# A change to a kernel

A Trainium2 kernel in raw Bass. Each change is traced through the code before it is run; then its result is given, and at the end why.

## The inputs

The reference program's inputs, by name, type and shape:

~~~text
L0_attn_a_x: float32 [2, 1024, 128]
L0_attn_a_lnq_s: float32 [128]
L0_attn_a_lnq_b: float32 [128]
L0_attn_a_Wq: float32 [128, 1024]
L0_attn_a_bq: float32 [1024]
L0_attn_a_lnk_s: float32 [128]
L0_attn_a_lnk_b: float32 [128]
L0_attn_a_Wk: float32 [128, 1024]
L0_attn_a_bk: float32 [1024]
L0_attn_a_lnv_s: float32 [128]
L0_attn_a_lnv_b: float32 [128]
L0_attn_a_Wv: float32 [128, 1024]
L0_attn_a_bv: float32 [1024]
L0_attn_a_Wo: float32 [1024, 128]
L0_attn_a_bo: float32 [128]
L0_attn_a_lnm_s: float32 [128]
L0_attn_a_lnm_b: float32 [128]
L0_attn_a_W1: float32 [128, 256]
L0_attn_a_b1: float32 [256]
L0_attn_a_W2: float32 [256, 128]
L0_attn_a_b2: float32 [128]
L0_attn_b_W_Q: float32 [16, 64, 128]
L0_attn_b_b_Q: float32 [16, 64]
L0_attn_b_W_K: float32 [16, 64, 128]
L0_attn_b_b_K: float32 [16, 64]
L0_attn_b_W_V: float32 [16, 64, 128]
L0_attn_b_b_V: float32 [16, 64]
L0_attn_b_W_O: float32 [16, 128, 64]
L0_attn_b_b_O: float32 [128]
L0_ffn_gate_w: float32 [128, 8]
L0_ffn_gate_b: float32 [8]
L0_ffn_w1: float32 [8, 128, 512]
L0_ffn_b1: float32 [8, 512]
L0_ffn_w2: float32 [8, 512, 128]
L0_ffn_b2: float32 [8, 128]
L0_ffn_ws1: float32 [128, 512]
L0_ffn_bs1: float32 [512]
L0_ffn_ws2: float32 [512, 128]
L0_ffn_bs2: float32 [128]
~~~

## The kernel

This version passes the check below. Parts that the changes do not touch are left out, as marked.

~~~python
from contextlib import ExitStack
import concourse.bass as bass
from concourse import mybir
F32 = mybir.dt.float32
F16 = mybir.dt.float16
U32 = mybir.dt.uint32
ALU = mybir.AluOpType
ACT = mybir.ActivationFunctionType
AX = mybir.AxisListType
P = 128
B, S, D = 2, 1024, 128
TOK = B * S
NT = TOK // P
NG = TOK // 512
H, HD = 16, 64
PAIRS = H // 2
NIT = PAIRS * B
KT = S // P
NC = S // 512
U = NC * KT
E, HID = 8, 512
NE = E + 1
HT = HID // P
WS = 64.0
EPS = 1e-5
MASK = -999.0
SCALE_A = float(D) ** -0.5
SCALE_B = float(HD) ** -0.5
QB, KB, KA, QA = range(4)
QH, KL, KH, QL = range(4)
NM = KT * 2
M_STEPS = {3: 1, 4: 1, 5: 1, 6: 2, 7: 1, 8: 2, 9: 1, 10: 1, 11: 1, 12: 1, 13: 1, 14: 2, 15: 1}
M_STEPS_FIRST = {7: 1, 8: 2, 9: 2, 10: 2, 11: 2, 12: 2, 13: 2, 14: 2, 15: 1}
def extras(u, first, last):
    out = []
    lead = 4 if first else 0
    if first and u < 4:
        out += [("N", NM // 2 + 2 * u), ("N", NM // 2 + 2 * u + 1)]
    if not last:
        if u == lead:
            out.append(("Q", 0))
        if u == lead + 1:
            out.append(("K", 0))
        if u == lead + 2:
            out.append(("V", 0))
    if not first:
        if u == 2:
            out.append(("L", 1))
        if u == 7:
            out.append(("Y", 1))
    if u == (5 if first else 3):
        out.append(("T", 1))
    if u == 10:
        out.append(("L", 0))
    if not last:
        steps = M_STEPS_FIRST if first else M_STEPS
        done = sum(n for v, n in steps.items() if v < u)
        out += [("M", done + i) for i in range(steps.get(u, 0))]
        if u == (13 if first else 10):
            out.append(("T", 0))
    if 2 <= u < 6 and not first:
        out.append(("R", 4 + u - 2))
    if 10 <= u < 14:
        out.append(("R", u - 10))
    if u == U - 1:
        out.append(("Y", 0))
    return out
PROLOGUE = [("Q", 0), ("K", 0), ("V", 0)] + [("M", i) for i in range(NM // 2)] + [("T", 0)]
def ring_of(first, last):
    return [x for u in range(U) for x in extras(u, first, last) if x[0] not in "LR"]
PRO = len(PROLOGUE)
R0 = len(ring_of(True, False))
R1 = len(ring_of(False, False))
def at(n, value):
    return isinstance(n, int) and n == value
def ring_base(n, first):
    return PRO if first else n * R1 + (PRO + R0 - R1)
def build(nc, t, out):
    with ExitStack() as ctx:
        def sb(name, shape, dt):
            return ctx.enter_context(nc.sbuf_tensor(name, shape, dt))
        def sem(name):
            return ctx.enter_context(nc.semaphore(name))
        ps = ctx.enter_context(nc.psum_tensor("ps", [P, 8, 512], F32))
        x = sb("x", [P, NT, D], F32)
        xn = sb("xn", [P, NT, D], F32)
        xs = [sb(f"xs{v}", [P, 2, TOK], F16) for v in range(3)]
        xT32 = xs[1][:].rearrange("p a n -> p (a n)").bitcast(F32)
# ... lines 89 to 105 left out
        ln_sb = sb("ln_sb", [P, 4, 2], F32)
# ... lines 107 to 117 left out
        heads = [sb(f"heads{b}", [P, 2, 4, S], F16) for b in range(2)]
# ... lines 119 to 129 left out
        now_b1 = sb("now_b1", [P, HT], F32)
# ... lines 131 to 158 left out
        pt_flat = pt[:].rearrange("p a b n -> p (a b n)")
        tmp_tok = pt_flat[:, 0:NT * D].rearrange("p (t d) -> p t d", t=NT)
        tmp_m = xs[2][:].rearrange("p a n -> p (a n)").bitcast(F32).rearrange("p (t d) -> p t d", t=NT)
        h1T = heads[0][:].rearrange("p a b n -> p (a b n)").bitcast(F32).rearrange("p (i n) -> p i n", i=2)
        h32 = pt_flat.rearrange("p (r n) -> p r n", r=8)
        hsplit = [heads[b][:].rearrange("p a b n -> p (a b n)")[:, 0:2 * HT * 512]
                  .rearrange("p (s i n) -> p s i n", s=2, i=HT) for b in range(2)]
        loads = {}
# ... lines 167 to 178 left out
        rows_ready = sem("rows_ready")
        class Norm:
            STEPS = 14
            def __init__(self, name, src, dst, before, twice=None):
                self.src, self.dst, self.before, self.twice = src, dst, before, twice
                self.stats = sem(name + "_norm_stats")
                self.root = sem(name + "_norm_root")
                self.done = sem(name + "_norm_done")
                if twice is not None:
                    self.var2 = sem(name + "_norm_var2")
                    self.root2 = sem(name + "_norm_root2")
                    self.done2 = sem(name + "_norm_done2")
            def out(self):
                return self.dst if self.twice is None else self.twice
            def tile_done(self, i):
                return (self.done if self.twice is None else self.done2), 5 * (i // 4) + i % 4 + 2
            def dve_stats(self, e, g):
                e.wait_ge(*self.before[g])
                for i in range(4 * g, 4 * g + 4):
                    nc.vector.bn_stats(st[:, i, :], self.src[:, i, :]).then_inc(self.stats, 1)
                e.wait_ge(self.stats, 9 * g + 4)
                for i in range(4 * g, 4 * g + 4):
                    nc.vector.bn_aggr(mv[:, i, :], st[:, i, :]).then_inc(self.stats, 1)
                e.wait_ge(self.stats, 9 * g + 8)
                r = slice(4 * g, 4 * g + 4)
                nc.vector.tensor_scalar(var[:, r], mv[:, r, 1], EPS, None, ALU.add).then_inc(self.stats, 1)
            def act_root(self, e, g):
                e.wait_ge(self.stats, 9 * g + 9)
                nc.scalar.activation(std[:, 4 * g:4 * g + 4], var[:, 4 * g:4 * g + 4], ACT.Sqrt).then_inc(self.root, 1)
            def dve_norm(self, e, g):
                e.wait_ge(self.root, g + 1)
                nc.vector.reciprocal(rstd[:, 4 * g:4 * g + 4], std[:, 4 * g:4 * g + 4]).then_inc(self.done, 1)
                e.wait_ge(self.done, 5 * g + 1)
                for i in range(4 * g, 4 * g + 4):
                    nc.vector.tensor_scalar(self.dst[:, i, :], self.src[:, i, :], mv[:, i, 0:1], rstd[:, i:i + 1],
                                            ALU.subtract, ALU.mult).then_inc(self.done, 1)
# ... lines 215 to 232 left out
        class Turn:
            def __init__(self, name, norm, variants, banks, free=None):
                self.norm, self.variants, self.banks = norm, variants, banks
                self.free = free or {}
                self.n = len(variants)
                self.full = sem(name + "_turned")
                self.hi = sem(name + "_high")
                self.f32 = sem(name + "_affine")
                self.lo = sem(name + "_low")
                self.split = any(v[3] is not None for v in variants)
# ... lines 243 to 249 left out
            def pe(self, e, g):
                if g in self.free:
                    e.wait_ge(*self.free[g])
                if g >= 2 and self.banks[g] == self.banks[g - 2]:
                    e.wait_ge(self.f32, (g - 1) * self.n)
                for i in range(4):
                    e.wait_ge(*self.norm.tile_done(4 * g + i))
                    last = nc.tensor.transpose(ps[:, self.banks[g], P * i:P * i + P], self.norm.out()[:, 4 * g + i, :], ident[:])
                last.then_inc(self.full, 1)
            def act(self, e, g):
                e.wait_ge(self.full, g + 1)
                for v, (scale, offset, out32, split) in enumerate(self.variants):
                    q = g * self.n + v
                    if split is not None:
                        nc.scalar.activation(split[:, 0, 512 * g:512 * g + 512], ps[:, self.banks[g], :], ACT.Identity,
                                             bias=offset, scale=scale).then_inc(self.hi, 1)
                    if out32 is None and q >= 4:
                        e.wait_ge(self.lo, q - 3)
                    nc.scalar.activation(self.out32(g, v), ps[:, self.banks[g], :], ACT.Identity,
                                         bias=offset, scale=scale).then_inc(self.f32, 1)
            def dve(self, e, g):
                for v, (_, _, _, split) in enumerate(self.variants):
                    q = g * self.n + v
                    hi, lo = (split[:, k, 512 * g:512 * g + 512] for k in range(2))
                    e.wait_ge(self.hi, q + 1)
                    e.wait_ge(self.f32, q + 1)
                    nc.vector.tensor_tensor(lo, self.out32(g, v), hi, ALU.subtract).then_inc(self.lo, 1)
        class Attention:
            def __init__(self, name, scale, masked, xq, xk, xv, y, turn, w_sem, wo_sem):
                self.scale, self.masked, self.x3, self.y, self.turn = scale, masked, (xq, xk, xv), y, turn
                self.beside = {}
                self.w_sem, self.wo_sem = w_sem, wo_sem
                def s(what):
                    return sem(f"{name}_{what}")
                self.wsplit_hi = s("w_high")
                self.wsplit_lo = s("w_low")
                self.y_init = s("y_init")
                self.ring_full = s("ring_full")
                self.f_ready = s("f_ready")
                self.hi_ready = s("hi_ready")
                self.lo_ready = s("lo_ready")
                self.v_ready = s("v_ready")
                self.max_ready = s("max_ready")
                self.mtmp_ready = s("mtmp_ready")
                self.mneg_ready = s("mneg_ready")
                self.mrow_ready = s("mrow_ready")
                self.assembled = s("assembled")
                self.max_rows = [s(f"max_rows{c}") for c in range(NC)]
                self.scores = s("scores")
                self.probs = s("probs")
                self.pv = s("pv")
                self.summed = s("summed")
                self.o_copied = s("o_copied")
                self.sums = s("sums")
                self.rec_ready = s("rec_ready")
                self.att_ready = s("att_ready")
                self.y_added = s("y_added")
# ... lines 307 to 324 left out
            def pe(self, e):
                e.wait_ge(*self.turn.ready(1))
                e.wait_ge(self.wsplit_lo, 3)
                uses = PROLOGUE
                for k, use in enumerate(uses):
                    if k >= 2:
                        e.wait_ge(*self.freed(uses[k - 2], -1))
                    self.pe_use(e, use, -1, 0, 1, k)
                self.turn.pe(e, 2)
                self.turn.pe(e, 3)
                e.wait_ge(self.turn.f32, 3 * self.turn.n)
                self.pe_iteration(e, 0, 0, 0, True, False)
                with e.Fori(0, NIT // 2 - 1) as j:
                    self.pe_iteration(e, 2 * j + 1, j, 1, False, False)
                    self.pe_iteration(e, 2 * j + 2, j + 1, 0, False, False)
                self.pe_iteration(e, NIT - 1, PAIRS - 1, 1, False, True)
                self.pe_pv(e, NIT - 1, 1, U - 1)
            def pe_last_sums(self, e):
                self.pe_sums(e, NIT, 1)
            def pe_last_y(self, e):
                self.pe_y(e, NIT, 1, ps[:, 4:6, :], PAIRS - 1)
            def pe_iteration(self, e, n, p, b, first, last):
                uses = ring_of(first, last)
                before = PROLOGUE if first else ring_of(at(n, 1), False)
# ... lines 349 to 460 left out
            def pe_y(self, e, n, i, slot, p):
                e.wait_ge(self.att_ready, 2 * n + 1 if i == 0 else 2 * n)
                for k in range(4):
                    last = nc.tensor.matmul(slot[:, 0, P * k:P * k + P], att[:, i, P * k:P * k + P],
                                            wo[:, p, :] if isinstance(p, int) else wo[:, bass.ds(p, 1), :].rearrange("p a n -> p (a n)"),
                                            start=True, stop=True)
                last.then_inc(self.ring_full, 1)
# ... lines 468 to 470 left out
            def act(self, e):
                self.act_prologue(e)
                e.wait_ge(self.lo_ready, 2)
                self.turn.act(e, 2)
                self.turn.act(e, 3)
                self.act_iteration(e, 0, 0, 0, True, False)
                with e.Fori(0, NIT // 2 - 1) as j:
                    self.act_iteration(e, 2 * j + 1, j, 1, False, False)
                    self.act_iteration(e, 2 * j + 2, j + 1, 0, False, False)
                self.act_iteration(e, NIT - 1, PAIRS - 1, 1, False, True)
                self.act_copy_o(e, NIT - 1, 1)
# ... lines 482 to 531 left out
            def act_copy_o(self, e, n, c):
# ... lines 533 to 535 left out
                elif not at(n, 0):
                    e.wait_ge(self.att_ready, 2 * n - 1)
                nc.scalar.activation(ou[:, c, :], ps[:, 6, :], ACT.Copy).then_inc(self.o_copied, 1)
            def dve_weights(self, e):
                for i in range(3):
# ... lines 541 to 543 left out
            def dve(self, e):
                for k, use in enumerate(PROLOGUE):
                    self.dve_use(e, use, -1, 0, 1, k, k)
                self.turn.dve(e, 2)
                self.turn.dve(e, 3)
                e.wait_ge(self.wo_sem, 32)
                y = self.y
                nc.vector.tensor_tensor(y[:], y[:], bo[:].rearrange("p (a n) -> p a n", a=1).broadcast_to([P, NT, D]),
                                        ALU.add).then_inc(self.y_init, 1)
                self.dve_iteration(e, 0, 0, 0, True, False)
                with e.Fori(0, NIT // 2 - 1) as j:
                    self.dve_iteration(e, 2 * j + 1, j, 1, False, False)
                    self.dve_iteration(e, 2 * j + 2, j + 1, 0, False, False)
                self.dve_iteration(e, NIT - 1, PAIRS - 1, 1, False, True)
            def dve_last_normalise(self, e):
                for piece in range(4):
                    self.dve_normalise(e, NIT, 1, piece)
            def dve_last_y(self, e):
                self.dve_add_y(e, NIT, 1, 1, ps[:, 4:6, :], NIT * R1 + (PRO + R0 - R1) - self.ahead + 1)
            ahead = R1 - len(ring_of(False, True))
            def raw_weights(self, i):
                return (acc[:, 0].rearrange("p h n -> p (h n)"), acc[:, 1].rearrange("p h n -> p (h n)"),
# ... lines 566 to 628 left out
            def dve_add_y(self, e, n, i, b, slot, full):
                if full is not None:
                    e.wait_ge(self.ring_full, full)
                done = 2 * n if i == 0 else 2 * n - 1
                if at(n, 0) and i == 0:
                    e.wait_ge(self.y_init, 1)
                else:
                    e.wait_ge(self.y_added, done)
                first = b * KT + 4 * i
                ys = self.y[:, first:first + 4, :]
                nc.vector.tensor_tensor(ys, ys, slot[:, 0, :].rearrange("p (t n) -> p t n", t=4), ALU.add)\
                    .then_inc(self.y_added, 1)
            Y_DONE = 2 * NIT
# ... lines 642 to 683 left out
        class Mlp:
            def __init__(self, turn, attn):
                self.turn, self.attn = turn, attn
                self.up = sem("mlp_up")
                self.gelu = sem("mlp_gelu")
                self.down = sem("mlp_down")
                self.x_b2 = sem("mlp_x_b2")
                self.x_h = sem("mlp_x_h")
                self.x_ready = sem("mlp_x_ready")
            def pe_up(self, e, g):
                if g == 0:
                    e.wait_ge(loads["mlp"], 16 * 4)
                e.wait_ge(self.turn.f32, g + 1)
                for i in range(2):
                    k = 2 * g + i
                    if k == 0:
                        e.wait_ge(self.attn.probs, 2 * U * NIT)
                    elif k == 1:
                        e.wait_ge(self.attn.o_copied, 2 * NIT)
                    else:
                        e.wait_ge(self.gelu, k - 1)
                    nc.tensor.matmul(ps[:, 5 + k % 2, :], mw1[:, P * i:P * i + P], xT32[:, 512 * g:512 * g + 512],
                                     start=True, stop=True).then_inc(self.up, 1)
            def pe_down(self, e, g):
                e.wait_ge(self.gelu, 2 * g + 2)
                for k in range(4):
                    for i in range(2):
                        last = nc.tensor.matmul(ps[:, self.turn.banks[g], P * k:P * k + P],
                                                h1T[:, i, 512 * g + P * k:512 * g + P * k + P],
                                                mw2[:, i, :], start=(i == 0), stop=(i == 1))
                last.then_inc(self.down, 1)
            def act(self, e, g):
                for i in range(2):
                    k = 2 * g + i
                    e.wait_ge(self.up, k + 1)
                    nc.scalar.activation(h1T[:, i, 512 * g:512 * g + 512], ps[:, 5 + k % 2, :], ACT.Gelu_apprx_tanh,
                                         bias=mb1[:, i:i + 1]).then_inc(self.gelu, 1)
# ... lines 721 to 724 left out
            def dve_h(self, e, g):
                e.wait_ge(self.x_b2, 1)
                e.wait_ge(self.attn.y_added, 2 * NIT - 3 + g)
                xg = x[:, 4 * g:4 * g + 4, :]
                nc.vector.tensor_tensor(xg, xg, xn[:, 4 * g:4 * g + 4, :], ALU.add).then_inc(self.x_h, 1)
            def dve_down(self, e, g):
                e.wait_ge(self.down, g + 1)
                e.wait_ge(self.x_h, g + 1)
                xg = x[:, 4 * g:4 * g + 4, :]
                nc.vector.tensor_tensor(xg, xg, ps[:, self.turn.banks[g], :].rearrange("p (t n) -> p t n", t=4), ALU.add)\
                    .then_inc(self.x_ready, 1)
        class Moe:
            def __init__(self, name, turn):
                self.turn = turn
                def s(what):
                    return sem(f"{name}_{what}")
                self.logits = s("logits")
                self.gate = s("gate_dve")
                self.gexp = s("gate_exp")
                self.b1_ready = s("b1_ready")
                self.up = s("up")
                self.gelu = s("gelu")
                self.hi = s("high")
                self.lo = s("low")
                self.down = s("down")
                self.combined = s("combined")
            NK = NE * NG
            G_LG, G_MAX = 1, 1 + NT
            G_IDX = 1 + 2 * NT
            G_D = G_IDX + 2
            G_END = G_D + 10
            def pe_gate(self, e):
                e.wait_ge(*self.turn.ready(NG - 1))
                e.wait_ge(small_lo, 2)
                for i in range(NT):
                    o = ps[:, 6, E * i:E * i + E]
                    hi, lo = (xs[0][:, k, P * i:P * i + P] for k in range(2))
                    nc.tensor.matmul(o, hi, gwh[:], start=True, stop=False)
                    nc.tensor.matmul(o, hi, gwl[:], start=False, stop=False)
                    last = nc.tensor.matmul(o, lo, gwh[:], start=False, stop=True)
                last.then_inc(self.logits, 1)
            def pe(self, e, after):
                self.pe_expert(e, 0)
                with e.Fori(1, NE - 1) as ex:
                    self.pe_expert(e, ex)
                for c in range(NG):
                    if c < 3:
                        self.pe_up(e, NE - 1, c + 1, False)
                    self.pe_down(e, NE - 1, c)
                    after(c)
            def pe_expert(self, e, ex):
                for c in range(NG):
                    self.pe_up(e, ex if c < NG - 1 else ex + 1, (c + 1) % NG, False)
                    self.pe_down(e, ex, c)
            def pe_up(self, e, ex, c, start):
                for i in range(HT):
                    if not start:
                        e.wait_ge(self.gelu, 16 * ex + 4 * c + i - 3)
                    if isinstance(ex, int):
                        hi, lo = (w[:, ex, P * i:P * i + P] for w in (w1h, w1l))
                    else:
                        hi, lo = (w[:].rearrange("p e n -> p (e n)")[:, bass.ds(ex * HID + P * i, P)] for w in (w1h, w1l))
                    cols = slice(512 * c, 512 * c + 512)
                    nc.tensor.matmul(ps[:, i, :], hi, xs[0][:, 0, cols], start=True, stop=False)
                    nc.tensor.matmul(ps[:, i, :], hi, xs[0][:, 1, cols], start=False, stop=False)
                    nc.tensor.matmul(ps[:, i, :], lo, xs[0][:, 0, cols], start=False, stop=True).then_inc(self.up, 1)
            def pe_down(self, e, ex, c):
                k = 4 * ex + c
                if not (at(ex, 0) and c < 2):
                    e.wait_ge(self.combined, 4 * k - 4)
                e.wait_ge(self.lo, 4 * k + 4)
                hs = hsplit[c % 2]
                for i in range(4):
                    o = ps[:, 4 + c % 2, P * i:P * i + P]
                    cols = slice(P * i, P * i + P)
                    for q in range(HT):
                        if isinstance(ex, int):
                            hi, lo = (w[:, ex, P * q:P * q + P] for w in (w2h, w2l))
                        else:
                            hi, lo = (w[:].rearrange("p e n -> p (e n)")[:, bass.ds(ex * HID + P * q, P)] for w in (w2h, w2l))
                        nc.tensor.matmul(o, hs[:, 0, q, cols], hi, start=(q == 0), stop=False)
                        nc.tensor.matmul(o, hs[:, 0, q, cols], lo, start=False, stop=False)
                        nc.tensor.matmul(o, hs[:, 1, q, cols], hi, start=False, stop=False)
                    offset = fb2s[:, ex * D:ex * D + D] if isinstance(ex, int) else fb2s[:, bass.ds(ex * D, D)]
                    last = nc.tensor.matmul(o, ones16[:], offset, start=False, stop=True)
                last.then_inc(self.down, 1)
            def act_gate(self, e):
                e.wait_ge(self.gate, self.G_D)
                nc.scalar.activation(ge[:], gd[:], ACT.Exp).then_inc(self.gexp, 1)
            def act(self, e, between, after):
                self.act_chunk(e, 0, 2)
                self.act_chunk(e, 0, 3)
                between()
                with e.Fori(1, NE - 1) as ex:
                    self.act_offsets(e, ex)
                    for c in range(NG):
                        self.act_chunk(e, ex, c)
                self.act_offsets(e, NE - 1)
                for c in range(NG):
                    self.act_chunk(e, NE - 1, c)
                    after(c)
            def act_offsets(self, e, ex):
                if at(ex, 0):
                    nc.scalar.copy(now_b1[:], fb1[:, 0, :]).then_inc(self.b1_ready, 1)
                else:
                    e.wait_ge(self.gelu, 16 * ex)
                    nc.scalar.copy(spare[:, 3:4], spare[:, 0:1])
                    src = fb1[:, ex, :] if isinstance(ex, int) else \
                        fb1[:].rearrange("p e n -> p (e n)")[:, bass.ds(ex * HT, HT)]
                    nc.scalar.copy(now_b1[:], src).then_inc(self.b1_ready, 1)
                e.wait_ge(self.b1_ready, ex + 1)
            def act_chunk(self, e, ex, c):
                for i in range(HT):
                    k = 4 * c + i
                    if not (at(ex, 0) and k < 8):
                        e.wait_ge(self.lo, 16 * ex + k - 7)
                    e.wait_ge(self.up, 16 * ex + k + 1)
                    nc.scalar.activation(h32[:, k % 8, :], ps[:, i, :], ACT.Gelu, bias=now_b1[:, i:i + 1], scale=1.0 / WS)\
                        .then_inc(self.gelu, 1)
            def dve(self, e, between, after):
                self.dve_expert(e, 0)
                between()
                with e.Fori(1, NE - 1) as ex:
                    self.dve_expert(e, ex)
                for c in range(NG):
                    if c < 3:
                        self.dve_split(e, NE - 1, c + 1, False)
                    self.dve_combine(e, NE - 1, c)
                    after(c)
# ... lines 854 to 892 left out
            def dve_expert(self, e, ex):
                for c in range(NG):
                    self.dve_split(e, ex if c < NG - 1 else ex + 1, (c + 1) % NG, False)
                    self.dve_combine(e, ex, c)
            def dve_split(self, e, ex, c, start):
                hs = hsplit[c % 2]
                if not (start or (at(ex, 0) and c < 2)):
                    e.wait_ge(self.down, 4 * ex + c - 1)
                for i in range(HT):
                    n = 16 * ex + 4 * c + i + 1
                    src = h32[:, (4 * c + i) % 8, :]
                    e.wait_ge(self.gelu, n)
                    nc.vector.tensor_copy(hs[:, 0, i, :], src).then_inc(self.hi, 1)
                    e.wait_ge(self.hi, n)
                    nc.vector.tensor_tensor(hs[:, 1, i, :], src, hs[:, 0, i, :], ALU.subtract).then_inc(self.lo, 1)
            def dve_combine(self, e, ex, c):
                k = 4 * ex + c
                e.wait_ge(self.down, k + 1)
                if not (at(ex, 0)):
                    e.wait_ge(self.combined, 4 * (k - 3))
                for i in range(4):
                    tile = 4 * c + i
                    w = combs[:, ex, tile:tile + 1] if isinstance(ex, int) else \
                        combs[:].rearrange("p e t -> p (e t)")[:, bass.ds(ex * NT + tile, 1)]
                    nc.vector.scalar_tensor_tensor(out=x[:, tile, :], in0=ps[:, 4 + c % 2, P * i:P * i + P], scalar=w,
                                                   in1=x[:, tile, :], op0=ALU.mult, op1=ALU.add).then_inc(self.combined, 1)
        norm_a = Norm("a", x, xn, [(loads[f"x{g}"], 16) for g in range(NG)], twice=tmp_tok)
        turn_a = Turn("a", norm_a, [(ln_sb[:, v, 0:1], ln_sb[:, v, 1:2], None, xs[v]) for v in range(3)], [6, 7, 6, 7])
        attn_a = Attention("attn_a", SCALE_A, True, xs[0], xs[1], xs[2], xn, turn_a, loads["wa"], loads["woa"])
        norm_m = Norm("m", xn, tmp_m, [(attn_a.y_added, 2 * NIT - 3 + g) for g in range(NG)])
        turn_m = Turn("m", norm_m, [(ln_sb[:, 3, 0:1], ln_sb[:, 3, 1:2], xT32, None)], [2, 3, 0, 1])
        mlp = Mlp(turn_m, attn_a)
        norm_f1 = Norm("f1", x, xn, [(mlp.x_ready, g + 1) for g in range(NG)])
        turn_f1 = Turn("f1", norm_f1, [(1.0, 0.0, None, xs[0])], [7, 6, 7, 6], free={1: (mlp.gelu, 2 * NG)})
        moe1 = Moe("moe1", turn_f1)
        norm_b = Norm("b", x, xn, [moe1.x_ready(g) for g in range(NG)])
        turn_b = Turn("b", norm_b, [(1.0, 0.0, None, xs[0])], [6, 7, 6, 7])
        attn_b = Attention("attn_b", SCALE_B, False, xs[0], xs[0], xs[0], x, turn_b, loads["wb"], loads["wob"])
        norm_f2 = Norm("f2", x, xn, [(attn_b.y_added, 2 * NIT - 3 + g) for g in range(NG)])
        turn_f2 = Turn("f2", norm_f2, [(1.0, 0.0, None, xs[0])], [5, 6, 5, 6],
                       free={0: (attn_b.probs, 2 * U * NIT), 1: (attn_b.o_copied, 2 * NIT)})
        moe2 = Moe("moe2", turn_f2)
        def nothing(*_):
            pass
        def act_expert_weights(e, ex):
            e.wait_ge(staged[ex % 3], 32 * (ex // 3 + 1))
            nc.scalar.activation(w1h[:, ex, :], stage[:, ex % 3, 0:HID], ACT.Copy, scale=WS).then_inc(w_hi, 1)
            nc.scalar.activation(w2h[:, ex, :], stage[:, ex % 3, HID:2 * HID], ACT.Copy, scale=WS).then_inc(w_hi, 1)
        def dve_expert_weights(e, ex):
            for i, (hi, lo) in enumerate(((w1h, w1l), (w2h, w2l))):
# ... lines 943 to 958 left out
        WEIGHT_STEP = {0: 0, 1: 1, 2: 2, 5: 3, 6: 4, 7: 5, 10: 6, 11: 7, 12: 8}
        for u, ex in WEIGHT_STEP.items():
# ... lines 961 to 1032 left out
        def _(act):
# ... lines 1034 to 1050 left out
            mlp.act(act, 1)
            turn_m.act(act, 2)
            mlp.act(act, 2)
            norm_m.act_root(act, 3)
            norm_f1.act_root(act, 0)
            norm_f1.act_root(act, 1)
            turn_m.act(act, 3)
            mlp.act(act, 3)
            norm_f1.act_root(act, 2)
            turn_f1.act(act, 0)
            turn_f1.act(act, 1)
            norm_f1.act_root(act, 3)
            act.wait_ge(loads["ffn"], 16 * 3)
            moe1.act_offsets(act, 0)
            moe1.act_chunk(act, 0, 0)
            turn_f1.act(act, 2)
            turn_f1.act(act, 3)
            moe1.act_chunk(act, 0, 1)
            moe1.act_gate(act)
            def after(c):
                if c >= 2:
                    norm_b.act_root(act, c - 2)
            moe1.act(act, lambda: attn_b.act_weights(act), after)
            turn_b.act(act, 0)
            turn_b.act(act, 1)
            norm_b.act_root(act, 2)
            norm_b.act_root(act, 3)
            attn_b.act(act)
            turn_f2.act(act, 0)
            turn_f2.act(act, 1)
            norm_f2.act_root(act, 2)
            act.wait_ge(attn_b.summed, 14 * NIT)
            moe2.act_offsets(act, 0)
            moe2.act_chunk(act, 0, 0)
            turn_f2.act(act, 2)
            norm_f2.act_root(act, 3)
            turn_f2.act(act, 3)
            moe2.act_chunk(act, 0, 1)
            moe2.act_gate(act)
            moe2.act(act, nothing, nothing)
        @block.vector
        def _(dve):
# ... lines 1093 to 1102 left out
            attn_a.dve_weights(dve)
            attn_a.dve(dve)
            norm_m.dve_stats(dve, 2)
            mlp.dve_h(dve, 0)
            mlp.dve_h(dve, 1)
            attn_a.dve_last_normalise(dve)
            norm_m.dve_norm(dve, 2)
            mlp.dve_h(dve, 2)
            attn_a.dve_last_y(dve)
            norm_m.dve_stats(dve, 3)
            mlp.dve_h(dve, 3)
            for g in (0, 1):
                mlp.dve_down(dve, g)
                norm_f1.dve_stats(dve, g)
            norm_m.dve_norm(dve, 3)
            norm_f1.dve_norm(dve, 0)
            norm_f1.dve_norm(dve, 1)
            mlp.dve_down(dve, 2)
            norm_f1.dve_stats(dve, 2)
            mlp.dve_down(dve, 3)
            norm_f1.dve_stats(dve, 3)
            norm_f1.dve_norm(dve, 2)
            turn_f1.dve(dve, 0)
            turn_f1.dve(dve, 1)
            norm_f1.dve_norm(dve, 3)
            moe1.dve_split(dve, 0, 0, True)
            turn_f1.dve(dve, 2)
            turn_f1.dve(dve, 3)
            moe1.dve_gate(dve)
            def after(c):
                norm_b.dve_stats(dve, c)
                if c >= 1:
                    norm_b.dve_norm(dve, c - 1)
# ... lines 1136 to 1138 left out
            norm_b.dve_norm(dve, 3)
            attn_b.dve(dve)
            norm_f2.dve_stats(dve, 2)
            turn_f2.dve(dve, 0)
            turn_f2.dve(dve, 1)
            attn_b.dve_last_normalise(dve)
            norm_f2.dve_norm(dve, 2)
            attn_b.dve_last_y(dve)
            norm_f2.dve_stats(dve, 3)
            moe2.dve_split(dve, 0, 0, True)
            norm_f2.dve_norm(dve, 3)
            turn_f2.dve(dve, 2)
            turn_f2.dve(dve, 3)
            moe2.dve_gate(dve)
            moe2.dve(dve, nothing, nothing)
        @block.tensor
        def _(pe):
            pe.wait_ge(loads["const"], 16 * 5)
            pe.wait_ge(const_ready, 3)
            turn_a.pe(pe, 0)
            turn_a.pe(pe, 1)
            pe.wait_ge(rows_ready, 2)
            attn_a.pe(pe)
            turn_m.pe(pe, 0)
            turn_m.pe(pe, 1)
            mlp.pe_up(pe, 0)
            mlp.pe_up(pe, 1)
            attn_a.pe_last_sums(pe)
            turn_m.pe(pe, 2)
            mlp.pe_up(pe, 2)
            mlp.pe_down(pe, 0)
            attn_a.pe_last_y(pe)
            mlp.pe_down(pe, 1)
            mlp.pe_down(pe, 2)
            turn_m.pe(pe, 3)
            mlp.pe_up(pe, 3)
            turn_f1.pe(pe, 0)
            mlp.pe_down(pe, 3)
            turn_f1.pe(pe, 1)
            pe.wait_ge(w_lo, 2 * NE)
            pe.wait_ge(turn_f1.lo, 1)
            moe1.pe_up(pe, 0, 0, True)
            turn_f1.pe(pe, 2)
            turn_f1.pe(pe, 3)
            moe1.pe_gate(pe)
            def after(c):
                if c >= 2:
                    turn_b.pe(pe, c - 2)
            moe1.pe(pe, after)
            pe.wait_ge(rows_ready, 4)
            attn_b.pe(pe)
            turn_f2.pe(pe, 0)
            turn_f2.pe(pe, 1)
            pe.wait_ge(turn_f2.lo, 1)
            pe.wait_ge(attn_b.y_added, 2 * NIT - 1)
            moe2.pe_up(pe, 0, 0, True)
            attn_b.pe_last_sums(pe)
            attn_b.pe_last_y(pe)
            turn_f2.pe(pe, 2)
            turn_f2.pe(pe, 3)
            moe2.pe_gate(pe)
            moe2.pe(pe, nothing)
def kernel(**inputs):
# ... lines 1202 to 1210 left out
    arrays = {
        "x": a["attn_a_x"],
        "ident": np.eye(128, dtype=np.float32), "ident16": np.eye(128, dtype=np.float16),
        "mrows": np.stack([first, last])[None], "iota": np.tile(np.arange(E, dtype=np.float32), (128, 1)),
# ... lines 1215 to 1230 left out
    for name, v in arrays.items():
        v = np.ascontiguousarray(v)
        feeds[f"in_{name}"] = v
        aps[name] = nc.dram_tensor(f"in_{name}", v.shape, _mybir.dt.from_np(v.dtype), kind="ExternalInput").ap()
    out = nc.dram_tensor("out_0", (B, S, D), _mybir.dt.float32, kind="ExternalOutput").ap()
# ... lines 1236 to 1239 left out
~~~

## The check

Each version is built for the chip and then run in the instruction-level simulator with its race detector on. The run must end, and the outputs must be finite and agree with the reference within bounds. A version can fail by a data race, a semaphore race, a deadlock, NaN or inf, wrong values, a read of memory that it has not written, or a refusal by the build. The simulator fills memory that was never written with NaN and refuses most reads of bytes that still belong to an earlier tile.

## Change 1, to the kernel above

~~~diff
--- before.py
+++ after.py
@@ -29,13 +29,14 @@
 QB, KB, KA, QA = range(4)
 QH, KL, KH, QL = range(4)
 NM = KT * 2
+AHEAD = 11
 M_STEPS = {3: 1, 4: 1, 5: 1, 6: 2, 7: 1, 8: 2, 9: 1, 10: 1, 11: 1, 12: 1, 13: 1, 14: 2, 15: 1}
 M_STEPS_FIRST = {7: 1, 8: 2, 9: 2, 10: 2, 11: 2, 12: 2, 13: 2, 14: 2, 15: 1}
 def extras(u, first, last):
     out = []
     lead = 4 if first else 0
     if first and u < 4:
-        out += [("N", NM // 2 + 2 * u), ("N", NM // 2 + 2 * u + 1)]
+        out += [("N", i) for i in ((AHEAD,), (AHEAD + 1,), (AHEAD + 2,), (AHEAD + 3, AHEAD + 4))[u]]
     if not last:
         if u == lead:
             out.append(("Q", 0))
@@ -65,7 +66,8 @@
     if u == U - 1:
         out.append(("Y", 0))
     return out
-PROLOGUE = [("Q", 0), ("K", 0), ("V", 0)] + [("M", i) for i in range(NM // 2)] + [("T", 0)]
+PROLOGUE = [("Q", 0), ("K", 0)] + [("M", i) for i in range(NM // 2)] + [("T", 0), ("V", 0)] + \
+    [("M", i) for i in range(NM // 2, AHEAD)]
 def ring_of(first, last):
     return [x for u in range(U) for x in extras(u, first, last) if x[0] not in "LR"]
 PRO = len(PROLOGUE)
@@ -159,7 +161,7 @@
         pt_flat = pt[:].rearrange("p a b n -> p (a b n)")
         tmp_tok = pt_flat[:, 0:NT * D].rearrange("p (t d) -> p t d", t=NT)
         tmp_m = xs[2][:].rearrange("p a n -> p (a n)").bitcast(F32).rearrange("p (t d) -> p t d", t=NT)
-        h1T = heads[0][:].rearrange("p a b n -> p (a b n)").bitcast(F32).rearrange("p (i n) -> p i n", i=2)
+        h1T = heads[1][:].rearrange("p a b n -> p (a b n)").bitcast(F32).rearrange("p (i n) -> p i n", i=2)
         h32 = pt_flat.rearrange("p (r n) -> p r n", r=8)
         hsplit = [heads[b][:].rearrange("p a b n -> p (a b n)")[:, 0:2 * HT * 512]
                   .rearrange("p (s i n) -> p s i n", s=2, i=HT) for b in range(2)]
@@ -250,8 +252,9 @@
             def pe(self, e, g):
                 if g in self.free:
                     e.wait_ge(*self.free[g])
-                if g >= 2 and self.banks[g] == self.banks[g - 2]:
-                    e.wait_ge(self.f32, (g - 1) * self.n)
+                before = [k for k in range(g) if self.banks[k] == self.banks[g]]
+                if before:
+                    e.wait_ge(self.f32, (before[-1] + 1) * self.n)
                 for i in range(4):
                     e.wait_ge(*self.norm.tile_done(4 * g + i))
                     last = nc.tensor.transpose(ps[:, self.banks[g], P * i:P * i + P], self.norm.out()[:, 4 * g + i, :], ident[:])
@@ -275,7 +278,8 @@
                     e.wait_ge(self.f32, q + 1)
                     nc.vector.tensor_tensor(lo, self.out32(g, v), hi, ALU.subtract).then_inc(self.lo, 1)
         class Attention:
-            def __init__(self, name, scale, masked, xq, xk, xv, y, turn, w_sem, wo_sem):
+            def __init__(self, name, scale, masked, xq, xk, xv, y, turn, w_sem, wo_sem, rows, last_bank):
+                self.rows, self.last_y = rows, ps[:, last_bank:last_bank + 2, :]
                 self.scale, self.masked, self.x3, self.y, self.turn = scale, masked, (xq, xk, xv), y, turn
                 self.beside = {}
                 self.w_sem, self.wo_sem = w_sem, wo_sem
@@ -330,8 +334,10 @@
                     if k >= 2:
                         e.wait_ge(*self.freed(uses[k - 2], -1))
                     self.pe_use(e, use, -1, 0, 1, k)
-                self.turn.pe(e, 2)
-                self.turn.pe(e, 3)
+                    if use == ("M", 1):
+                        self.turn.pe(e, 2)
+                        self.turn.pe(e, 3)
+                e.wait_ge(rows_ready, self.rows)
                 e.wait_ge(self.turn.f32, 3 * self.turn.n)
                 self.pe_iteration(e, 0, 0, 0, True, False)
                 with e.Fori(0, NIT // 2 - 1) as j:
@@ -342,7 +348,7 @@
             def pe_last_sums(self, e):
                 self.pe_sums(e, NIT, 1)
             def pe_last_y(self, e):
-                self.pe_y(e, NIT, 1, ps[:, 4:6, :], PAIRS - 1)
+                self.pe_y(e, NIT, 1, self.last_y, PAIRS - 1)
             def pe_iteration(self, e, n, p, b, first, last):
                 uses = ring_of(first, last)
                 before = PROLOGUE if first else ring_of(at(n, 1), False)
@@ -544,7 +550,8 @@
             def dve(self, e):
                 for k, use in enumerate(PROLOGUE):
                     self.dve_use(e, use, -1, 0, 1, k, k)
-                self.turn.dve(e, 2)
+                    if use == ("V", 0):
+                        self.turn.dve(e, 2)
                 self.turn.dve(e, 3)
                 e.wait_ge(self.wo_sem, 32)
                 y = self.y
@@ -559,7 +566,7 @@
                 for piece in range(4):
                     self.dve_normalise(e, NIT, 1, piece)
             def dve_last_y(self, e):
-                self.dve_add_y(e, NIT, 1, 1, ps[:, 4:6, :], NIT * R1 + (PRO + R0 - R1) - self.ahead + 1)
+                self.dve_add_y(e, NIT, 1, 1, self.last_y, NIT * R1 + (PRO + R0 - R1) - self.ahead + 1)
             ahead = R1 - len(ring_of(False, True))
             def raw_weights(self, i):
                 return (acc[:, 0].rearrange("p h n -> p (h n)"), acc[:, 1].rearrange("p h n -> p (h n)"),
@@ -690,7 +697,7 @@
                 self.x_b2 = sem("mlp_x_b2")
                 self.x_h = sem("mlp_x_h")
                 self.x_ready = sem("mlp_x_ready")
-            def pe_up(self, e, g):
+            def pe_up(self, e, g, bank_read=None):
                 if g == 0:
                     e.wait_ge(loads["mlp"], 16 * 4)
                 e.wait_ge(self.turn.f32, g + 1)
@@ -698,6 +705,8 @@
                     k = 2 * g + i
                     if k == 0:
                         e.wait_ge(self.attn.probs, 2 * U * NIT)
+                    elif k == 2 * NG - 1:
+                        e.wait_ge(bank_read[0], bank_read[1])
                     elif k == 1:
                         e.wait_ge(self.attn.o_copied, 2 * NIT)
                     else:
@@ -745,6 +754,7 @@
                 self.up = s("up")
                 self.gelu = s("gelu")
                 self.hi = s("high")
+                self.last_hi = s("last_high")
                 self.lo = s("low")
                 self.down = s("down")
                 self.combined = s("combined")
@@ -764,7 +774,10 @@
                     last = nc.tensor.matmul(o, lo, gwh[:], start=False, stop=True)
                 last.then_inc(self.logits, 1)
             def pe(self, e, after):
-                self.pe_expert(e, 0)
+                self.pe_up(e, 0, 3, False)
+                self.pe_down(e, 0, 2)
+                self.pe_up(e, 1, 0, False)
+                self.pe_down(e, 0, 3)
                 with e.Fori(1, NE - 1) as ex:
                     self.pe_expert(e, ex)
                 for c in range(NG):
@@ -812,7 +825,6 @@
                 e.wait_ge(self.gate, self.G_D)
                 nc.scalar.activation(ge[:], gd[:], ACT.Exp).then_inc(self.gexp, 1)
             def act(self, e, between, after):
-                self.act_chunk(e, 0, 2)
                 self.act_chunk(e, 0, 3)
                 between()
                 with e.Fori(1, NE - 1) as ex:
@@ -821,7 +833,7 @@
                         self.act_chunk(e, ex, c)
                 self.act_offsets(e, NE - 1)
                 for c in range(NG):
-                    self.act_chunk(e, NE - 1, c)
+                    self.act_chunk(e, NE - 1, c, True)
                     after(c)
             def act_offsets(self, e, ex):
                 if at(ex, 0):
@@ -833,19 +845,30 @@
                         fb1[:].rearrange("p e n -> p (e n)")[:, bass.ds(ex * HT, HT)]
                     nc.scalar.copy(now_b1[:], src).then_inc(self.b1_ready, 1)
                 e.wait_ge(self.b1_ready, ex + 1)
-            def act_chunk(self, e, ex, c):
+            def act_chunk(self, e, ex, c, high=False):
                 for i in range(HT):
                     k = 4 * c + i
                     if not (at(ex, 0) and k < 8):
                         e.wait_ge(self.lo, 16 * ex + k - 7)
                     e.wait_ge(self.up, 16 * ex + k + 1)
+                    if high:
+                        if i == 0:
+                            e.wait_ge(self.down, 4 * ex + c - 1)
+                        nc.scalar.activation(hsplit[c % 2][:, 0, i, :], ps[:, i, :], ACT.Gelu, bias=now_b1[:, i:i + 1],
+                                             scale=1.0 / WS).then_inc(self.last_hi, 1)
                     nc.scalar.activation(h32[:, k % 8, :], ps[:, i, :], ACT.Gelu, bias=now_b1[:, i:i + 1], scale=1.0 / WS)\
                         .then_inc(self.gelu, 1)
             def dve(self, e, between, after):
-                self.dve_expert(e, 0)
+                self.dve_combine(e, 0, 0)
+                self.dve_combine(e, 0, 1)
+                self.dve_split(e, 0, 3, False)
+                self.dve_combine(e, 0, 2)
+                self.dve_split(e, 1, 0, False)
+                self.dve_combine(e, 0, 3)
                 between()
-                with e.Fori(1, NE - 1) as ex:
+                with e.Fori(1, NE - 2) as ex:
                     self.dve_expert(e, ex)
+                self.dve_expert(e, NE - 2)
                 for c in range(NG):
                     if c < 3:
                         self.dve_split(e, NE - 1, c + 1, False)
@@ -902,8 +925,11 @@
                     n = 16 * ex + 4 * c + i + 1
                     src = h32[:, (4 * c + i) % 8, :]
                     e.wait_ge(self.gelu, n)
-                    nc.vector.tensor_copy(hs[:, 0, i, :], src).then_inc(self.hi, 1)
-                    e.wait_ge(self.hi, n)
+                    if at(ex, NE - 1):
+                        e.wait_ge(self.last_hi, 4 * c + i + 1)
+                    else:
+                        nc.vector.tensor_copy(hs[:, 0, i, :], src).then_inc(self.hi, 1)
+                        e.wait_ge(self.hi, n)
                     nc.vector.tensor_tensor(hs[:, 1, i, :], src, hs[:, 0, i, :], ALU.subtract).then_inc(self.lo, 1)
             def dve_combine(self, e, ex, c):
                 k = 4 * ex + c
@@ -918,18 +944,20 @@
                                                    in1=x[:, tile, :], op0=ALU.mult, op1=ALU.add).then_inc(self.combined, 1)
         norm_a = Norm("a", x, xn, [(loads[f"x{g}"], 16) for g in range(NG)], twice=tmp_tok)
         turn_a = Turn("a", norm_a, [(ln_sb[:, v, 0:1], ln_sb[:, v, 1:2], None, xs[v]) for v in range(3)], [6, 7, 6, 7])
-        attn_a = Attention("attn_a", SCALE_A, True, xs[0], xs[1], xs[2], xn, turn_a, loads["wa"], loads["woa"])
+        attn_a = Attention("attn_a", SCALE_A, True, xs[0], xs[1], xs[2], xn, turn_a, loads["wa"], loads["woa"], 2, 4)
         norm_m = Norm("m", xn, tmp_m, [(attn_a.y_added, 2 * NIT - 3 + g) for g in range(NG)])
-        turn_m = Turn("m", norm_m, [(ln_sb[:, 3, 0:1], ln_sb[:, 3, 1:2], xT32, None)], [2, 3, 0, 1])
+        turn_m = Turn("m", norm_m, [(ln_sb[:, 3, 0:1], ln_sb[:, 3, 1:2], xT32, None)], [2, 3, 0, 7])
         mlp = Mlp(turn_m, attn_a)
         norm_f1 = Norm("f1", x, xn, [(mlp.x_ready, g + 1) for g in range(NG)])
-        turn_f1 = Turn("f1", norm_f1, [(1.0, 0.0, None, xs[0])], [7, 6, 7, 6], free={1: (mlp.gelu, 2 * NG)})
+        turn_f1 = Turn("f1", norm_f1, [(1.0, 0.0, None, xs[0])], [6, 7, 6, 6],
+                       free={0: (mlp.gelu, 6), 1: (attn_a.rec_ready, 8 * NIT), 3: (mlp.gelu, 8)})
+        turn_m.free[3] = (turn_f1.f32, 2)
         moe1 = Moe("moe1", turn_f1)
         norm_b = Norm("b", x, xn, [moe1.x_ready(g) for g in range(NG)])
         turn_b = Turn("b", norm_b, [(1.0, 0.0, None, xs[0])], [6, 7, 6, 7])
-        attn_b = Attention("attn_b", SCALE_B, False, xs[0], xs[0], xs[0], x, turn_b, loads["wb"], loads["wob"])
+        attn_b = Attention("attn_b", SCALE_B, False, xs[0], xs[0], xs[0], x, turn_b, loads["wb"], loads["wob"], 4, 6)
         norm_f2 = Norm("f2", x, xn, [(attn_b.y_added, 2 * NIT - 3 + g) for g in range(NG)])
-        turn_f2 = Turn("f2", norm_f2, [(1.0, 0.0, None, xs[0])], [5, 6, 5, 6],
+        turn_f2 = Turn("f2", norm_f2, [(1.0, 0.0, None, xs[0])], [5, 6, 5, 7],
                        free={0: (attn_b.probs, 2 * U * NIT), 1: (attn_b.o_copied, 2 * NIT)})
         moe2 = Moe("moe2", turn_f2)
         def nothing(*_):
@@ -1051,41 +1079,45 @@
             mlp.act(act, 1)
             turn_m.act(act, 2)
             mlp.act(act, 2)
+            norm_f1.act_root(act, 0)
+            turn_f1.act(act, 0)
+            norm_f1.act_root(act, 1)
             norm_m.act_root(act, 3)
-            norm_f1.act_root(act, 0)
-            norm_f1.act_root(act, 1)
+            turn_f1.act(act, 1)
+            norm_f1.act_root(act, 2)
+            turn_f1.act(act, 2)
+            act.wait_ge(loads["ffn"], 16 * 3)
+            act.wait_ge(attn_a.summed, 14 * NIT)
+            moe1.act_offsets(act, 0)
+            moe1.act_chunk(act, 0, 0)
             turn_m.act(act, 3)
             mlp.act(act, 3)
-            norm_f1.act_root(act, 2)
-            turn_f1.act(act, 0)
-            turn_f1.act(act, 1)
+            moe1.act_chunk(act, 0, 1)
             norm_f1.act_root(act, 3)
-            act.wait_ge(loads["ffn"], 16 * 3)
-            moe1.act_offsets(act, 0)
-            moe1.act_chunk(act, 0, 0)
-            turn_f1.act(act, 2)
+            moe1.act_chunk(act, 0, 2)
             turn_f1.act(act, 3)
-            moe1.act_chunk(act, 0, 1)
             moe1.act_gate(act)
             def after(c):
                 if c >= 2:
                     norm_b.act_root(act, c - 2)
             moe1.act(act, lambda: attn_b.act_weights(act), after)
+            norm_b.act_root(act, 2)
             turn_b.act(act, 0)
             turn_b.act(act, 1)
-            norm_b.act_root(act, 2)
             norm_b.act_root(act, 3)
             attn_b.act(act)
+            norm_f2.act_root(act, 2)
             turn_f2.act(act, 0)
             turn_f2.act(act, 1)
-            norm_f2.act_root(act, 2)
-            act.wait_ge(attn_b.summed, 14 * NIT)
+            act.wait_ge(attn_b.summed, 14 * NIT - 2)
             moe2.act_offsets(act, 0)
             moe2.act_chunk(act, 0, 0)
             turn_f2.act(act, 2)
+            act.wait_ge(attn_b.summed, 14 * NIT)
+            moe2.act_chunk(act, 0, 1)
             norm_f2.act_root(act, 3)
+            moe2.act_chunk(act, 0, 2)
             turn_f2.act(act, 3)
-            moe2.act_chunk(act, 0, 1)
             moe2.act_gate(act)
             moe2.act(act, nothing, nothing)
         @block.vector
@@ -1103,30 +1135,32 @@
             attn_a.dve_weights(dve)
             attn_a.dve(dve)
             norm_m.dve_stats(dve, 2)
-            mlp.dve_h(dve, 0)
-            mlp.dve_h(dve, 1)
+            norm_m.dve_norm(dve, 2)
+            for g in range(3):
+                mlp.dve_h(dve, g)
+            mlp.dve_down(dve, 0)
+            norm_f1.dve_stats(dve, 0)
             attn_a.dve_last_normalise(dve)
-            norm_m.dve_norm(dve, 2)
-            mlp.dve_h(dve, 2)
+            norm_f1.dve_norm(dve, 0)
+            mlp.dve_down(dve, 1)
+            norm_f1.dve_stats(dve, 1)
             attn_a.dve_last_y(dve)
             norm_m.dve_stats(dve, 3)
             mlp.dve_h(dve, 3)
-            for g in (0, 1):
-                mlp.dve_down(dve, g)
-                norm_f1.dve_stats(dve, g)
-            norm_m.dve_norm(dve, 3)
-            norm_f1.dve_norm(dve, 0)
-            norm_f1.dve_norm(dve, 1)
             mlp.dve_down(dve, 2)
             norm_f1.dve_stats(dve, 2)
+            norm_f1.dve_norm(dve, 1)
+            turn_f1.dve(dve, 0)
+            norm_m.dve_norm(dve, 3)
+            norm_f1.dve_norm(dve, 2)
+            turn_f1.dve(dve, 1)
+            turn_f1.dve(dve, 2)
+            moe1.dve_split(dve, 0, 0, True)
             mlp.dve_down(dve, 3)
             norm_f1.dve_stats(dve, 3)
-            norm_f1.dve_norm(dve, 2)
-            turn_f1.dve(dve, 0)
-            turn_f1.dve(dve, 1)
+            moe1.dve_split(dve, 0, 1, False)
             norm_f1.dve_norm(dve, 3)
-            moe1.dve_split(dve, 0, 0, True)
-            turn_f1.dve(dve, 2)
+            moe1.dve_split(dve, 0, 2, False)
             turn_f1.dve(dve, 3)
             moe1.dve_gate(dve)
             def after(c):
@@ -1139,15 +1173,17 @@
             norm_b.dve_norm(dve, 3)
             attn_b.dve(dve)
             norm_f2.dve_stats(dve, 2)
+            norm_f2.dve_norm(dve, 2)
             turn_f2.dve(dve, 0)
             turn_f2.dve(dve, 1)
+            turn_f2.dve(dve, 2)
             attn_b.dve_last_normalise(dve)
-            norm_f2.dve_norm(dve, 2)
+            moe2.dve_split(dve, 0, 0, True)
             attn_b.dve_last_y(dve)
             norm_f2.dve_stats(dve, 3)
-            moe2.dve_split(dve, 0, 0, True)
+            moe2.dve_split(dve, 0, 1, False)
             norm_f2.dve_norm(dve, 3)
-            turn_f2.dve(dve, 2)
+            moe2.dve_split(dve, 0, 2, False)
             turn_f2.dve(dve, 3)
             moe2.dve_gate(dve)
             moe2.dve(dve, nothing, nothing)
@@ -1157,44 +1193,54 @@
             pe.wait_ge(const_ready, 3)
             turn_a.pe(pe, 0)
             turn_a.pe(pe, 1)
-            pe.wait_ge(rows_ready, 2)
             attn_a.pe(pe)
             turn_m.pe(pe, 0)
             turn_m.pe(pe, 1)
             mlp.pe_up(pe, 0)
             mlp.pe_up(pe, 1)
-            attn_a.pe_last_sums(pe)
             turn_m.pe(pe, 2)
             mlp.pe_up(pe, 2)
             mlp.pe_down(pe, 0)
-            attn_a.pe_last_y(pe)
+            attn_a.pe_last_sums(pe)
             mlp.pe_down(pe, 1)
             mlp.pe_down(pe, 2)
-            turn_m.pe(pe, 3)
-            mlp.pe_up(pe, 3)
             turn_f1.pe(pe, 0)
-            mlp.pe_down(pe, 3)
+            attn_a.pe_last_y(pe)
             turn_f1.pe(pe, 1)
+            turn_f1.pe(pe, 2)
             pe.wait_ge(w_lo, 2 * NE)
             pe.wait_ge(turn_f1.lo, 1)
             moe1.pe_up(pe, 0, 0, True)
-            turn_f1.pe(pe, 2)
+            turn_m.pe(pe, 3)
+            mlp.pe_up(pe, 3, bank_read=(turn_f1.f32, 3))
+            pe.wait_ge(turn_f1.lo, 2)
+            moe1.pe_up(pe, 0, 1, False)
+            moe1.pe_down(pe, 0, 0)
+            mlp.pe_down(pe, 3)
+            pe.wait_ge(turn_f1.lo, 3)
+            moe1.pe_up(pe, 0, 2, False)
+            moe1.pe_down(pe, 0, 1)
             turn_f1.pe(pe, 3)
             moe1.pe_gate(pe)
             def after(c):
                 if c >= 2:
                     turn_b.pe(pe, c - 2)
             moe1.pe(pe, after)
-            pe.wait_ge(rows_ready, 4)
             attn_b.pe(pe)
             turn_f2.pe(pe, 0)
             turn_f2.pe(pe, 1)
             pe.wait_ge(turn_f2.lo, 1)
             pe.wait_ge(attn_b.y_added, 2 * NIT - 1)
             moe2.pe_up(pe, 0, 0, True)
+            turn_f2.pe(pe, 2)
             attn_b.pe_last_sums(pe)
+            pe.wait_ge(turn_f2.lo, 2)
+            moe2.pe_up(pe, 0, 1, False)
+            moe2.pe_down(pe, 0, 0)
             attn_b.pe_last_y(pe)
-            turn_f2.pe(pe, 2)
+            pe.wait_ge(turn_f2.lo, 3)
+            moe2.pe_up(pe, 0, 2, False)
+            moe2.pe_down(pe, 0, 1)
             turn_f2.pe(pe, 3)
             moe2.pe_gate(pe)
             moe2.pe(pe, nothing)
~~~

### Trace

**Step 1. The diff, hunk by hunk.**
- `AHEAD = 11`; the "N" extras become 11, 12, 13, then 14 and 15.
- `PROLOGUE` becomes Q, K, M0–7, T0, V, M8–10.
- `h1T` moves from `heads[0]` to `heads[1]`.
- `Turn.pe` waits for the latest earlier group in the same bank.
- `Attention` gains `rows` and `last_bank`. Turns 2 and 3 run inside the prologue: after M1 on PE, and turn 2 after V on DVE.
- `Mlp.pe_up` takes `bank_read` for k = 7.
- `Moe` gains `last_hi`; the last expert's high half is written by ACT. DVE's loop stops at 6 and expert 7 is static.
- Banks: `turn_m` [2,3,0,7], `turn_f1` [6,7,6,6], `turn_f2` [5,6,5,7]; last y goes to bank 4 (a) or 6 (b).
- ACT, DVE and PE schedules are reordered; more of expert 0 runs before each gate.

**Step 2. Ring counts.** `PRO` goes from 12 to 15. The first ring had 8 N + 3 + T + 16 M + T + Y = 30 uses and now has 27. Both sums are 42, so `PRO + R0 - R1` stays 42 - 23 = 19 and later iterations keep their positions. M8–10 plus N11–15 cover 8 to 15 once. Position 12, where iteration 0 used to start, now holds M8, and iteration 0 starts at 15, an odd position. `ring_slot`, `slot` and the freed waits are left out, so whether the parity follows is not visible; `PRO` is a computed constant.

**Step 3. Can the prologue lock up?** PE runs Q, K, M0, M1, turns 2 and 3. Those transposes wait only for normalised tiles and the f32 counts of groups 0 and 1. ACT runs `act_prologue`, then waits `lo_ready` 2, then turns. In turn 3 of attention a, q = 10 waits `lo` 7, which DVE's turn 2 supplies after V. V uses the first batch, groups 0 and 1, already guarded by `turn.ready(1)`. No visible edge returns from ACT's turn to V. `act_prologue` is left out, as are the prologue's banks and what the moved `rows_ready` wait protects.

**Step 4. Does `h1T` clash with `hsplit`?** `heads[1]` is 8192 fp16 elements, 16 KiB; `hsplit[1]` covers its first 8 KiB, which is `h1T[:, 0, :]`. The first write there is `moe1.dve_split(0, 1)`. DVE comes to it after `mlp.dve_down(dve, 3)`, which waits `down` 4, so PE has read all of `h1T`. `dve_split(0, 0)` writes `heads[0]` only. The earlier readers of `heads[1]` on PE precede `mlp.up`, and the Trainium skill says that matmuls complete in program order.

**Step 5. Bank 6 around the Mlp.** k = 5 is read by gelu 6; `turn_f1.pe(0)` waits `(mlp.gelu, 6)`. Group 2 waits f32 1. `pe_up` k = 7 waits `(turn_f1.f32, 3)`. Group 3 waits `(mlp.gelu, 8)` and f32 3. The gate writes it after `turn.ready(3)`. Each reuse has a line.

**Step 6. Bank 7 and banks 0–5.** `turn_f1.pe(1)` waits `rec_ready` 8*NIT, and `turn_m.pe(3)` waits `turn_f1.f32` 2. `mlp.pe_down(3)` follows `pe_up(3)`, which waited `turn_m.f32` 4. Does `moe1.pe_up(0, 0, True)` overwrite mlp results in banks 2, 3 and 0? It waits `turn_f1.lo` 1, and that DVE subtraction follows `mlp.dve_down(dve, 2)` and stats that wait `x_ready` 3. Bank 4's last y is read before the splits that release `moe1.pe_down(0, 0)`. Bank 5 for `pe_down(0, 1)` waits `lo` 8, behind moe gelu 8, which ACT issues after mlp's gelu 8; ACT is strict FIFO.

**Step 7. Deadlock trace of the first reordered region.** DVE: m stats 2, m norm 2, h 0–2, down 0, f1 stats 0, last normalise. PE has issued `pe_down(0)` and then the last sums, so DVE goes on. ACT takes f1 root 0; DVE f1 norm 0; PE `turn_f1.pe(0)`; then `pe_last_y`, `dve_last_y`, m stats 3. ACT root 1 and m root 3 find their stats. DVE down 2, f1 stats 2, f1 norm 1, turn 0, m norm 3, f1 norm 2; ACT turn 1, root 2, turn 2, chunk (0,0). PE continues with `turn_m.pe(3)`, `pe_up(3)`, moe up (0,1), down (0,0) on `lo` 4, mlp down 3. DVE split (0,0) precedes its down 3, so it closes. Up (0,2) needs moe gelu 8 from chunk 1, and split (0,2) needs `down` 1, already issued. The group-3 normalisation follows root 3 after chunk 1. No cycle.

**Step 8. Shared norm statistics.** norm_m and norm_f1 share `st`, `mv` and `rstd` by group. f1 stats 3 comes after m norm 3 on DVE, and f1 stats 2 after m norm 2. f1 norm g overwrites `xn` group g only after `dve_h(g)` has consumed it.

**Step 9. Attention b's tail.** ACT starts chunk (0,0) at `summed` 14*NIT - 2. The chunk writes h32 rows 0–3. Fourteen sums per iteration fit seven per column block, so the two outstanding would be key tiles 6 and 7. If `pt` is a four-slot ring, those are rows 4–7; the adding lines are left out. Chunk (0,1), rows 4–7, waits for all 14*NIT. Bank 6 for last y: PE waited `turn_f2.lo` 2. Bank 5 for `pe_down(0,1)`: `turn_f2.lo` 3. Bank 7 for group 3: the last normalise precedes split (0,0), whose `lo` 4 PE waits for.
Order: DVE turn 2 needs ACT turn 2, which follows chunk 0 and PE's up (0,0), then `turn_f2.pe(2)`. Last y follows down (0,0), and DVE's split (0,0) precedes `dve_last_y`. It closes.

**Step 10. Expert 0 after the gate.** PE up (0,3), then down (0,2) waits `combined` 4; DVE begins with combine (0,0). Down (0,3) waits 8, from combine (0,1). Split (0,3) waits `down` 2. All are supplied.

**Step 11. Last expert.** `Fori(1, NE - 2)` must cover 1..6, as `Fori(1, NE - 1)` covered 1..7; static expert 7 calls `dve_split` with 8, so `at` is true. ACT chunk (8,0) waits `down` 31, issued before up (8,0). Chunk 1 waits 32, chunk 2 waits 33, chunk 3 waits 34; each earlier down precedes the matching up. These counts mean that `hsplit[c % 2]` was consumed two chunks before. DVE waits `last_hi` 4c+i+1 before subtracting, and PE's `lo` wait carries it on. The output is fp16 in SBUF, legal for ACT.

**Step 12. Unseen aliases.** `out32` scratch for `turn_f2` group 2 and the gate's buffer are left out; they now live beside more data (`hsplit[1]`, the last sums). No printed line shows an overlap.

**Step 13. Weighing.** The printed waits order every moved bank and buffer, and no cycle was found. The riskiest new access is chunk (0,0) writing h32 while two sums remain, closed by `14 * NIT - 2` if the slots are as counted. Next is ring parity with an odd prologue. The forecast is a pass, with a race in hidden slots or scratch as the main alternative.

Verdict before the run: it passes the check (chance of passing: 73 in 100).

### Result

The version passed the check.

## Why change 1 passed

A near version failed with a semaphore race:

~~~text
SemaphoreRace: Activation (I-1668) increments semaphore 183:moe1_high from 128 to 129 and is not ordered after DVE (I-4112)'s wait for it >= 125, which can be met by DVE (I-4110) (incremented it to 125) and also by this update: on hardware the wait may pass after either.
~~~

From that version to this one:

~~~diff
--- before.py
+++ after.py
@@ -755,4 +755,5 @@
                 self.gelu = s("gelu")
                 self.hi = s("high")
+                self.last_hi = s("last_high")
                 self.lo = s("low")
                 self.down = s("down")
@@ -855,5 +856,5 @@
                             e.wait_ge(self.down, 4 * ex + c - 1)
                         nc.scalar.activation(hsplit[c % 2][:, 0, i, :], ps[:, i, :], ACT.Gelu, bias=now_b1[:, i:i + 1],
-                                             scale=1.0 / WS).then_inc(self.hi, 1)
+                                             scale=1.0 / WS).then_inc(self.last_hi, 1)
                     nc.scalar.activation(h32[:, k % 8, :], ps[:, i, :], ACT.Gelu, bias=now_b1[:, i:i + 1], scale=1.0 / WS)\
                         .then_inc(self.gelu, 1)
@@ -925,7 +926,9 @@
                     src = h32[:, (4 * c + i) % 8, :]
                     e.wait_ge(self.gelu, n)
-                    if not at(ex, NE - 1):
+                    if at(ex, NE - 1):
+                        e.wait_ge(self.last_hi, 4 * c + i + 1)
+                    else:
                         nc.vector.tensor_copy(hs[:, 0, i, :], src).then_inc(self.hi, 1)
-                    e.wait_ge(self.hi, n)
+                        e.wait_ge(self.hi, n)
                     nc.vector.tensor_tensor(hs[:, 1, i, :], src, hs[:, 0, i, :], ALU.subtract).then_inc(self.lo, 1)
             def dve_combine(self, e, ex, c):
~~~

The easiest place to break was the count of finished high halves at the change to the last expert. `act_chunk` now writes `hsplit[c % 2][:, 0, i, :]` there, while DVE still copies expert 7's.

ACT's first such write waits for `self.lo` 121, `self.up` 129 and `self.down` 31. Count 31 is `pe_down` of expert 7, chunk 2, which needed `lo` 124. That matmul group can finish while DVE is still in `dve_split(7, 3)`, whose first wait on `self.hi` is for n = 16*7 + 12 + 1 = 125. Nothing printed puts ACT's increment after that wait, or after the copy's increment that the wait on `self.hi` counts.

The near version counted both writers on `self.hi`. Its message names this: ACT takes `moe1_high` from 128 to 129, unordered after DVE's wait for `>= 125`. With 124 standing, an early ACT increment could stand in for DVE's copy, and the subtraction could read an unfinished high half.

Here ACT increments `self.last_hi`, and DVE waits `e.wait_ge(self.last_hi, 4 * c + i + 1)`. Each semaphore then has one incrementing engine. `self.dve_expert(e, NE - 2)` outside the loop runs expert 7 with a plain integer, so its last `dve_split` gets ex = 8 and `at(ex, NE - 1)` holds. That the two writers race on one semaphore comes from the message and the code. What the near version would do on a chip is not run.

The trace in hindsight. Step 11 decided it in part. It recounted `down` 31 to 34, the static call with 8 and the `last_hi` wait correctly. It never asked why expert 8 may not share `self.hi` with DVE's waits 125 to 128, which is where the near version failed.

Step 13 is false where it says "The printed waits order every moved bank and buffer": steps 3, 9 and 12 leave the prologue's banks, the `pt` slots and the `out32` scratch to unprinted lines.

The counts in steps 2 to 11 recompute correctly: 30 to 27 uses, 42 - 23 = 19, `lo` 7 at q = 10. Steps 2, 3, 9 and 12 rested on left-out lines, step 9 also on a guess about key tiles 6 and 7. The pass settles ring parity, those slots and the scratch for the checker only.

To carry over. When part of a producer's work moves to another engine, check whether that engine's first increment of the shared semaphore is ordered, for every earlier wait on it, after that wait or after the increments that it counted; in this case it was ordered after neither for waits 125 to 128, and a separate semaphore with its own count was what kept each wait tied to one writer.
